# A change to a kernel

A Trainium2 kernel in raw Bass. Each change is traced through the code before it is run; then its result is given, and at the end why.

## The inputs

From the reference program:

~~~python
kernel_name = 'mk_recurrent_d1_jaxref_r8_95ae8a'
_drawn_inputs = setup_inputs
def setup_inputs(seed: int=0):
    np.random.seed(seed)
    _w = jnp.asarray
    def _L0_attn_setup():
        import jax, jax.numpy as jnp
        import numpy as np
        D_MODEL, N_HEADS, LATENT, ROPE = (512, 128, 64, 64)
        HEAD_DIM = D_MODEL // N_HEADS
        B, S = (2, 128)
        key = jax.random.key(seed)
        ks = jax.random.split(key, 9)
        def w(k, i, o):
            return jax.random.normal(k, (i, o), dtype=jnp.float32) * (1.0 / np.sqrt(i))
        return {'x': jax.random.normal(ks[0], (B, S, D_MODEL), dtype=jnp.float32), 'Wq_down': w(ks[1], D_MODEL, LATENT), 'Wq_up': w(ks[2], LATENT, N_HEADS * HEAD_DIM), 'Wq_rope': w(ks[3], D_MODEL, N_HEADS * ROPE), 'Wkv_down': w(ks[4], D_MODEL, LATENT), 'Wk_up': w(ks[5], LATENT, N_HEADS * HEAD_DIM), 'Wv_up': w(ks[6], LATENT, N_HEADS * HEAD_DIM), 'Wk_rope': w(ks[7], D_MODEL, ROPE), 'Wo': w(ks[8], N_HEADS * HEAD_DIM, D_MODEL)}
    _L0_attn_in = _L0_attn_setup()
    def _L0_ffn_setup():
        import jax, jax.numpy as jnp
        import numpy as np
        LORA_SCALING = 1.0 / 2.0
        def _qlora_linear(x, wq, A, B):
            w = jnp.tile(wq, (1, 4))
            base = x @ w.T
            lora = x @ A.T @ B.T
            return base + lora * LORA_SCALING
        key = jax.random.key(seed)
        ks = jax.random.split(key, 10)
        d, h, r = (512, 1376, 2)
        return {'x': jax.random.normal(ks[0], (16, 1, d), dtype=jnp.float32), 'w1q': jax.random.normal(ks[1], (h, d // 4), dtype=jnp.float32) * 0.02, 'a1': jax.random.normal(ks[2], (r, d), dtype=jnp.float32) * 0.02, 'b1': jax.random.normal(ks[3], (h, r), dtype=jnp.float32) * 0.02, 'w3q': jax.random.normal(ks[4], (h, d // 4), dtype=jnp.float32) * 0.02, 'a3': jax.random.normal(ks[5], (r, d), dtype=jnp.float32) * 0.02, 'b3': jax.random.normal(ks[6], (h, r), dtype=jnp.float32) * 0.02, 'w2q': jax.random.normal(ks[7], (d, h // 4), dtype=jnp.float32) * 0.02, 'a2': jax.random.normal(ks[8], (r, h), dtype=jnp.float32) * 0.02, 'b2': jax.random.normal(ks[9], (d, r), dtype=jnp.float32) * 0.02}
    _L0_ffn_in = _L0_ffn_setup()
    _d = {'L0_attn_x': _L0_attn_in['x'], 'L0_attn_Wq_down': _L0_attn_in['Wq_down'], 'L0_attn_Wq_up': _L0_attn_in['Wq_up'], 'L0_attn_Wq_rope': _L0_attn_in['Wq_rope'], 'L0_attn_Wkv_down': _L0_attn_in['Wkv_down'], 'L0_attn_Wk_up': _L0_attn_in['Wk_up'], 'L0_attn_Wv_up': _L0_attn_in['Wv_up'], 'L0_attn_Wk_rope': _L0_attn_in['Wk_rope'], 'L0_attn_Wo': _L0_attn_in['Wo'], 'L0_ffn_w1q': _L0_ffn_in['w1q'], 'L0_ffn_a1': _L0_ffn_in['a1'], 'L0_ffn_b1': _L0_ffn_in['b1'], 'L0_ffn_w3q': _L0_ffn_in['w3q'], 'L0_ffn_a3': _L0_ffn_in['a3'], 'L0_ffn_b3': _L0_ffn_in['b3'], 'L0_ffn_w2q': _L0_ffn_in['w2q'], 'L0_ffn_a2': _L0_ffn_in['a2'], 'L0_ffn_b2': _L0_ffn_in['b2']}
    _x0 = _d['L0_attn_x']
    _d['L0_attn_x'] = jax.random.normal(jax.random.fold_in(jax.random.key(seed), 1), (8, 256, 512), dtype=_x0.dtype)
    del _x0
    return _d
def setup_inputs(seed=0):
    import zlib
    import numpy as np
    out = dict(_drawn_inputs(seed))
    spreads = {}
    factors = {}
    for name, (base, spread) in spreads.items():
        noise = np.random.default_rng([zlib.crc32(name.encode()), seed]).standard_normal(out[name].shape)
        drawn = base * np.exp(spread * noise) if base else spread * noise
        out[name] = jnp.asarray(drawn.astype(out[name].dtype))
    for name, factor in factors.items():
        out[name] = (out[name] * factor).astype(out[name].dtype)
    return out
~~~

## The kernel

This version passes the check below. Parts that the changes do not touch are left out, as marked.

~~~python
import concourse.bass as bass
from concourse import mybir
# ... lines 3 to 8 stand in the diff
B, S, D = 8, 256, 512
T = B * S
H, HD, LAT, ROPE = 128, 4, 64, 64
KD = D // 128
GH, SH = 16, 4
G, NS = H // GH, GH // SH
PH = 2
G2 = H // (PH * NS)
NBP = B // 2
NT = G2 * NBP
SCALE = float(HD + ROPE) ** -0.5
FF = 1376
RANK = 2
FB = FF // 4
FR = [128, 128, FB - 256]
CH = 512
NC = T // CH
NE = 13
# ... lines 27 to 33 stand in the diff
        if offset:
            ctx.enter_context(nc.sbuf_tensor(f"below_{tensors[0][0]}", [128, offset // 4], F32))
        return [ctx.enter_context(nc.sbuf_tensor(name, shape, dt)) for name, shape, dt in tensors]
# ... lines 37 to 47 left out
        self.ct_lo, self.w_ready = ct_lo, w_ready
        self.proj_done = sem("proj_done")
        self.ct_in = [sem(f"ct_in{s}") for s in range(NS)]
        self.st_done = sem("st_done")
        self.av_done = sem("av_done")
        self.o_evac = sem("o_evac")
        self.o_stored = sem("o_stored")
# ... lines 55 to 57 left out
def hold(eng, passed, semaphore, value):
    eng.wait_ge(semaphore, value)
    eng.sem_inc(passed, 1)
def wait(eng, semaphore, value):
    if not (isinstance(value, int) and value <= 0):
        eng.wait_ge(semaphore, value)
def load_w(sp, w_stage, wq_rope, g, s, w_staged):
    sp.dma_start(w_stage[:, s % 2, :, :],
                 wq_rope[bass.ds(g // 2, 1), s].rearrange("o p (k a n) -> (o p) k a n", k=KD, a=2)
                 [:, :, bass.ds(g % 2, 1), :].rearrange("p k a n -> p k (a n)")).then_inc(w_staged[s % 2], 16)
def tiles_stored(eng, stored, tiles):
    for i in range(NST):
        uses = [u // NST + 1 for u in tiles if u % NST == i]
        if uses:
            eng.wait_ge(stored[i], 16 * max(uses))
def load_c(sp, c_dram, c_in, g, bp, c_loaded):
# ... lines 74 to 90 stand in the diff
    top = ExitStack()
    with top:
        def sb(ctx, name, shape, dt=F32):
            return ctx.enter_context(nc.sbuf_tensor(name, shape, dt))
        def sem(name):
            return top.enter_context(nc.semaphore(name))
        passed = sem("passed")
        stored = [sem(f"tile_stored{i}") for i in range(NST)]
        c_loaded = sem("c_loaded")
        ct_hi = sem("ct_hi")
        ct_lo = sem("ct_lo")
        ct_copy = sem("ct_copy")
        w_staged = [sem(f"w_staged{s}") for s in range(2)]
        w_hi = sem("w_hi")
        w_ready = sem("w_ready")
        pre = PreambleSemaphores(sem)
        at_sems = AttentionSemaphores(sem, ct_lo, w_ready)
        lora_raw, = region(nc, AT_KX, ("lora_raw", [64, T], F32))
        xs_sum, mk, own = region(nc, AT_P + 4 * NST * CH, ("xs_sum", [128, 2, CH // 128, 128], F32), ("mk", [128, 8], F32),
# ... lines 110 to 115 stand in the diff
            xl = sb(room, "xl", [128, KD, T], F32R)
            probs = sb(room, "probs", [128, NS, 2, 2, PH * S])
            w_stage = sb(room, "w_stage", [128, 2, KD, PH * ROPE])
            wh = sb(room, "wh", [128, NS, KD, PH * ROPE], F32R)
# ... lines 120 to 122 left out
            ident = sb(room, "ident", [128, 128])
            kc = sb(room, "kc", [128, T], F32R)
            krlh = sb(room, "krlh", [128, T], F32R)
            c_in = sb(room, "c_in", [128, CH])
            first = project_inputs(nc, sb, sem, passed, x_tok, wq_down, wkv_down, wk_rope, a1T, a3T, wv_up, wq_up, wk_up, v_dram, c_dram, s_dram,
# ... lines 128 to 134 stand in the diff
        block = top.enter_context(nc.Block())
# ... lines 136 to 165 left out
def project_inputs(nc, sb, sem, passed, x_tok, wq_down, wkv_down, wk_rope, a1T, a3T, wv_up, wq_up, wk_up, v_dram, c_dram, s_dram,
                   xh, xl, kc, krlh, c_in, ident, w_stage, wh, wl, wq_rope, w_staged, w_hi, w_ready, probs, stage,
                   stored, c_loaded, ct_hi, ct_lo, ct_copy, lora_raw, pre, mk, own, xn_even, xs_sum):
    NTL = CH // 128
    krh = kc[0:64, :]
    x_in = probs[:, :, :, :, :].rearrange("p a b c n -> p (a b c n)").rearrange("p (t d) -> p t d", d=D)
    ctx = ExitStack()
    with ctx:
# ... lines 174 to 180 left out
        cs = sb(ctx, "cs", [128, 2, CH], F32R)
# ... lines 182 to 480 left out
        def tensor(pe):
# ... lines 482 to 509 left out
            for c in range(NC):
# ... lines 511 to 515 left out
                wait(pe, pre.lora_raw_done, c)
# ... lines 517 to 521 left out
                for n in range(NE if c + 1 < NC else LATE[1][0]):
                    if n % 2 == 1 and n < 2 * NTL and c + 1 < NC:
                        transpose(c + 1, n // 2)
# ... lines 525 to 531 stand in the diff
    with ctx:
        slot1 = sb(ctx, "slot1", [128, NS, PH, 2, S], F32R)
        slot2 = sb(ctx, "slot2", [128, NS, PH, 2, S], F32R)
# ... lines 535 to 545 stand in the diff
        sx = ctx.enter_context(nc.psum_tensor("sx", [128, 2, 512], F32))
        pj = ctx.enter_context(nc.psum_tensor("pj", [128, 2 * S], F32))
        ob = ctx.enter_context(nc.psum_tensor("ob", [128, 2, S], F32))
        def bank(k):
            return ob[:, :, :].rearrange("p a n -> p (a n)") if k % 2 else pj[:, :]
# ... lines 551 to 556 stand in the diff
        s2_done = sem("s2_done")
        k_ready = at_sems.k_ready
        ct_in = at_sems.ct_in
# ... lines 560 to 563 left out
        mrow_ready = sem("mrow_ready")
# ... lines 565 to 570 stand in the diff
        o_evac = at_sems.o_evac
        o_stored = at_sems.o_stored
        class At:
            def __init__(self, g, first, last):
                self.g, self.first, self.last = g, first, last
            def live(self, k):
                return (k >= 0 or not self.first) and (k < STEPS or not self.last)
            def step(self, k):
# ... lines 579 to 584 stand in the diff
                body(at, k)
                head(eng, k)
            with eng.Fori(1, G2 - 1) as g:
# ... lines 588 to 594 left out
        def load_content(sp, at, k, heads=PH):
# ... lines 596 to 616 left out
        def sync(sp, head, tail):
# ... lines 618 to 622 left out
            def load_v(at, k):
# ... lines 624 to 628 left out
                sp.dma_start(v_it[:, bp % 2, :, :],
                             v_dram[bp * CH:(bp + 1) * CH, bass.ds(at.g * (PH * NS * HD), PH * NS * HD)]
                             .rearrange("(n p) d -> p n d", p=128)).then_inc(v_loaded, 16)
            def next_content(at, k):
# ... lines 633 to 635 left out
                load_c(sp, c_dram, c_in, at.g if bp else at.g + 1, bp, c_loaded)
            def store_o(at, k):
                bp = (k // NS) % NBP
                g = at.g if k >= 0 else at.g - 1
# ... lines 640 to 647 stand in the diff
            def body(at, k):
                if k % 2 and at.live(k - 3) and not (at.last and k > STEPS):
                    max_rows(at, k - 3)
                if at.live(k) and k < STEPS:
# ... lines 652 to 673 left out
        def gpsimd(pool, head, tail):
# ... lines 675 to 677 left out
            def body(at, k):
                s, u = k % NS, at.step(k)
                if at.live(k) and k < STEPS:
# ... lines 681 to 690 left out
                    if s == 2 and at.live(k + 2):
                        hold(pool, passed, k_ready, u + 1)
                        copies(k // NS + 1, at.turn(k) + 1)
# ... lines 694 to 713 stand in the diff
                for i in (1, 3):
                    nc.gpsimd.tensor_copy(c[:, i, :], c[:, 0, :]).then_inc(ct_copy, 1)
# ... lines 716 to 726 stand in the diff
                pads(s)
            pool.wait_ge(slot_zeroed, 2)
            pool.wait_ge(k1_filled, 2)
            pool.wait_ge(pre.krh_done, NC)
            groups(pool, body, head, tail)
        def scalar(act, head, tail):
            def content_hi(parity, t):
                act.wait_ge(c_loaded, 32 * (t + 1))
                nc.scalar.activation(content[parity % 2][:, 0, :], c_in[64:128, :], ACT.Copy).then_inc(ct_hi, 1)
            def body(at, k):
# ... lines 737 to 763 left out
                if at.live(k - 4) and k - 4 < STEPS:
                    exponentials(at, k - 4, 0)
                    if ending and k == STEPS + 1:
                        max_row(at, k - 3, sx[0:16, 0, 0:128])
                        p = (k - 3) // 2
                        act.wait_ge(mrow_ready, at.g * (STEPS // 2) + p + 1)
# ... lines 770 to 782 stand in the diff
                    refill(at.g, 3)
# ... lines 784 to 796 stand in the diff
            groups(act, body, head, tail)
        def vector(dve, head, tail):
            def content_lo(parity, t):
                c = content[parity % 2]
                dve.wait_ge(ct_hi, t + 1)
                nc.vector.tensor_tensor(c[:, 2, :], c_in[64:128, :], c[:, 0, :], ALU.subtract).then_inc(ct_lo, 1)
# ... lines 803 to 808 left out
            def body(at, k):
                if at.live(k - 2) and k - 2 < STEPS:
                    maxima(at, k - 2, 1)
                if at.live(k - 1) and k <= STEPS:
                    s = (k - 1) % NS
                    for e in range(PH):
                        dve.wait_ge(qh_done, 2 * at.step(k) + e - 1)
                        nc.vector.tensor_tensor(slot2[64:128, s, e, :, :],
                                                bank(k - 1)[64 * e:64 * e + 64, :].rearrange("p (a n) -> p a n", a=2),
# ... lines 818 to 824 stand in the diff
                        if at.last:
                            tail(dve, k, True)
# ... lines 827 to 832 stand in the diff
                s, v = k % NS, at.step(k)
# ... lines 834 to 853 stand in the diff
                if k % NS and k < 3 * NS and (k > NS or not at.first):
                    pe.wait_ge(o_evac, at.turn(k))
                if at.first and k == 0:
                    last = nc.tensor.transpose(row, mx[:, 0, :].bitcast(F32), ident[:, :])
                else:
                    if at.first and k == 2:
                        pe.wait_ge(unit_ready, 1)
                    last = nc.tensor.matmul(row, mx[:, (k // 2) % 2, :], unit[:, :], start=True, stop=True)
                last.then_inc(mt_done, 1)
# ... lines 863 to 868 stand in the diff
                        pe.wait_ge(pre.krh_copied, 16 * NC)
                    pe.wait_ge(mrow_in[s // 2], 16 * (at.turn(k) + 1))
                if at.live(k - 1):
                    pe.wait_ge(exp_done, 2 * v - 1 + kt)
# ... lines 873 to 928 left out
            def turn(at, k):
                for i in range(NS):
                    values(at, k + i, 0 if i else NS)
# ... lines 932 to 952 left out
def finish(nc, sb, at_sems, passed, sem, x_tok, xh, xl, lora, lora_raw, mk, ident, stored, s_dram, o_dram, r_dram, wo, w1qT, b1T, w3qT, b3T,
           w2qT, a2T, b2T, out_tok):
    NR = len(FR)
    NI = CH // 128
    MT = 11
# ... lines 958 to 960 left out
    x_raw_h, = region(nc, 0, ("x_raw_h", [128, KD, T], F32))
    a2, = region(nc, AT_A2, ("a2", [128, NR, 4, 32], F32))
    lora_hi, = region(nc, AT_CIN, ("lora_hi", [64, CH], F32R))
    den1 = [region(nc, at, (f"den1_{n}", [128, CH], F32))[0] for n, at in enumerate((AT_CIN, AT_KC + NR * CH * 4))]
    b13, b13_hi = region(nc, AT_W, ("b13", [128, 768], F32R), ("b13_hi", [128, 256], F32R))
    b13_raw, = region(nc, AT_W, ("b13_raw", [128, 768], F32))
    den, num = region(nc, AT_W + 4096, ("den", [128, KD, CH], F32), ("num", [128, KD, CH], F32))
    s_raw, sh = region(nc, AT_P, ("s_raw", [128, T], F32), ("sh", [128, T], F32R))
    sl, = region(nc, AT_P, ("sl", [128, T], F32R))
# ... lines 970 to 975 stand in the diff
# ... lines 976 to 987 left out
    with banks:
        up1, ap0, ap1, yp0, gp1, up0, gp0, zp = [
            banks.enter_context(nc.psum_tensor(name, [128, CH], F32))
# ... lines 991 to 1000 left out
    s_loaded = [sem(f"s_loaded{c}") for c in range(NC)]
    sh_done = sem("sh_done")
    sl_done = sem("sl_done")
# ... lines 1004 to 1020 left out
    den_loaded = sem("den_loaded")
    recip = sem("recip")
# ... lines 1023 to 1028 stand in the diff
    ol_done = sem("ol_done")
# ... lines 1030 to 1034 left out
    zh_done = sem("zh_done")
    z_done = sem("z_done")
# ... lines 1037 to 1045 left out
    def starting(c):
        return c == 0
    def ending(c):
        return c == NC - 1
# ... lines 1050 to 1057 stand in the diff
        for kt in range(KD):
            sp.dma_start(den[:, kt, :], r_dram[c % 2, 32 * kt:32 * kt + 32, :].unsqueeze(1).broadcast_to([32, HD, CH])
                         ).then_inc(den_spread, 16)
# ... lines 1061 to 1076 stand in the diff
            r = 32 * (2 * w + half)
# ... lines 1078 to 1082 left out
            for j in (0, 2) if half == 0 else (1,):
                lo = 3 * FB + 256 + 32 * j
                sp.dma_start(b13_rows[:, j // 2, 352:352 + PIECE[j]], src[:, lo:lo + PIECE[j]]
                             .unsqueeze(0).broadcast_to([LR // RANK, RANK, PIECE[j]])).then_inc(b_loaded, 16)
        if k in (5, 9):
# ... lines 1088 to 1093 left out
                         src[:, 3 * FB + 256:3 * FB + 320].rearrange("p (j f) -> p j f", j=2)).then_inc(w13_loaded[w], 16)
# ... lines 1095 to 1101 stand in the diff
            store_recip(sp, 0)
# ... lines 1103 to 1109 stand in the diff
                             a2T.rearrange("(j p) n -> p j n", j=4)[128 * r:128 * r + FR[r], :, :]).then_inc(a2_loaded, 16)
# ... lines 1111 to 1114 left out
        if k in (11, 13):
            sp.wait_ge(ab2_zero, 2)
            for j in range(2):
                row = 32 * (j + k - 11)
                sp.dma_start(b2_raw[row:row + 3 * RANK], blocks(b2T).unsqueeze(0).broadcast_to([3, RANK, 4, 128])).then_inc(b2_loaded, 16)
        if k == 16:
            sp.wait_ge(at_sems.proj_done, projected(15))
            load_num(sp, 0)
            for landed in at_sems.ct_in:
                sp.wait_ge(landed, 48 * NT)
            for row in (0, 32):
                sp.dma_start(lora[64 + row:64 + row + LR, :].bitcast(F32), lora[row:row + LR, :].bitcast(F32)).then_inc(lora_copied, 16)
# ... lines 1127 to 1139 stand in the diff
                sp.dma_start(xt[:, i % 2, :], x_tok[:, c * NI + i, :]).then_inc(xt_loaded[i % 2], 16)
            wait(sp, res_done, c * NI)
            load_xt(0)
            load_xt(1)
            if c + 1 < NC:
# ... lines 1145 to 1147 left out
                if c + 2 < NC:
# ... lines 1149 to 1154 stand in the diff
                        hs = slice(half * (CH // 2), (half + 1) * (CH // 2))
# ... lines 1156 to 1162 left out
                if i == 1 and c + 2 < NC:
                    sp.wait_ge(recip, c + 3)
# ... lines 1165 to 1171 stand in the diff
            sp.wait_ge(out_stored[i], 16 * (NC * NI // 2 + i))
    def pool_tail(pool, k):
        if k == 1:
            pool.wait_ge(at_sems.w_ready, NS * G2)
            nc.gpsimd.memset(b13_raw[:, :], 0.0).then_inc(b_zero, 1)
        if k in (4, 8):
# ... lines 1178 to 1184 stand in the diff
            pool.wait_ge(a2_loaded, 16 * NR)
# ... lines 1186 to 1197 stand in the diff
                if ending(c) and i == NI - 1:
                    break
# ... lines 1200 to 1214 stand in the diff
    def act_tail(act, k, waiting=False):
        if waiting:
            if k == 16:
                weight_o_hi(act, 1)
                act.wait_ge(w2_loaded, 16 * NR)
                for r in range(NR):
                    nc.scalar.activation(blocks(w2h[0:FR[r], r, :]), w2_raw[r][0:FR[r]], ACT.Copy).then_inc(w2_hi, 1)
                act.wait_ge(b2_loaded, 16 * 4)
# ... lines 1223 to 1228 stand in the diff
            wait(act, b_done, i)
            nc.scalar.activation(b13_hi[:, :], b13_raw[:, 256 * i:256 * i + 256], ACT.Copy, scale=0.5).then_inc(b_hi_done, 1)
        if k in (8, 12):
            w = k // 4 - 2
            act.wait_ge(w13_loaded[w], 48)
            for j in (0, 2):
                nc.scalar.activation(weight(xh, w)[:, j:j + 2, :], weight(x_raw, w)[:, j:j + 2, :],
                                     ACT.Copy).then_inc(w13_hi, 1)
# ... lines 1237 to 1278 left out
    def vector_head(dve, k, waiting=False):
        if waiting and k in (8, 12):
            for c in (0, 1) if k == 8 else (2, 3):
                cs = slice(c * CH, (c + 1) * CH)
                wait(dve, lora_done, c)
                nc.vector.tensor_copy(lora_hi[:, :], lora_raw[:, cs]).then_inc(lora_hi_done, 1)
# ... lines 1285 to 1292 stand in the diff
        nc.vector.tensor_tensor(wol[:, j:j + 2, :], wo_raw[:, j:j + 2, :], woh[:, j:j + 2, :],
# ... lines 1294 to 1299 stand in the diff
            if k == 16:
                weight_o_lo(dve, 0)
            return
        if k in (11, 14, 17):
            i = k // 3 - 3
            cs = slice(256 * i, 256 * i + 256)
            dve.wait_ge(b_hi_done, i + 1)
            nc.vector.tensor_scalar(b13_raw[:, cs], b13_raw[:, cs], mk[:, 2:3], None, ALU.mult).then_inc(b_masked, 1)
# ... lines 1308 to 1330 left out
    def vector_rest(dve):
# ... lines 1332 to 1362 left out
        def chunk(c):
# ... lines 1364 to 1388 left out
            wait(dve, z_done, c)
            nc.vector.tensor_copy(zh[:, :], zp[:, :]).then_inc(zh_done, 1)
            dve.wait_ge(zh_done, c + 1)
            wait(dve, y_done, c * NI)
            nc.vector.scalar_tensor_tensor(out=z[:, :], in0=zh[:, :], scalar=mk[:, 4:5], in1=zp[:, :],
                                           op0=ALU.mult, op1=ALU.add).then_inc(z_done, 1)
            for i in range(NI):
                if ending(c) and i == NI - 1:
# ... lines 1397 to 1400 left out
                if i < 2:
                    wait(dve, out_stored[i % 2], 16 * (c * (NI // 2)))
# ... lines 1403 to 1414 left out
        cs = slice(c * CH, (c + 1) * CH)
# ... lines 1416 to 1432 left out
    def tensor_rest(pe):
# ... lines 1434 to 1532 left out
        for c in range(NC):
# ... lines 1534 to 1540 stand in the diff
def kernel(**inputs):
# ... lines 1542 to 1555 left out
        elif name in ("Wq_up", "Wk_up"):
# ... lines 1557 to 1569 left out
~~~

## The check

Each version is built for the chip and then run in the instruction-level simulator with its race detector on. The run must end, and the outputs must be finite and agree with the reference within bounds. A version can fail by a data race, a semaphore race, a deadlock, NaN or inf, wrong values, a read of memory that it has not written, or a refusal by the build. The simulator fills memory that was never written with NaN and refuses most reads of bytes that still belong to an earlier tile.

## Change 1, to the kernel above

~~~diff
--- before.py
+++ after.py
@@ -3,6 +3,8 @@
 from contextlib import ExitStack
 F32 = mybir.dt.float32
 F32R = mybir.dt.float32r
+F16 = mybir.dt.float16
+BF16 = mybir.dt.bfloat16
 ALU = mybir.AluOpType
 ACT = mybir.ActivationFunctionType
 AX = mybir.AxisListType
@@ -27,7 +29,11 @@
 NST = 6
 EPS = 1e-5
 LATE = {1: (8, 9), 2: (10, 11), 3: (12,)}
-AT_PROBS, AT_W, AT_P, AT_KC, AT_CIN, AT_SLOTS, AT_KX, AT_A2 = 65536, 98304, 118784, 136192, 152576, 154624, 195584, 211200
+AT_PROBS, AT_W, AT_P, AT_KC, AT_CIN, AT_SLOTS, AT_KX, AT_A2 = 65536, 98304, 118784, 136192, 152576, 154624, 195584, 210336
+SPLIT_FROM = 2 * NS
+ROWS = 32
+NV, NL = 2 * HD + 2, 6 * HD + 2
+SHIFT = 46.0
 def region(nc, offset, *tensors):
     ctx = ExitStack()
     with ctx:
@@ -74,17 +80,12 @@
     for a in range(2):
         sp.dma_start(c_in[64 + 32 * a:96 + 32 * a, :],
                      c_dram[a, bass.ds(32 * g, 32), bp * CH:(bp + 1) * CH]).then_inc(c_loaded, 16)
-def load_attention(sp, o_dram, dst, n, c, loaded):
-    for kt in range(KD):
-        sp.dma_start(dst[:, kt, :],
-                     o_dram[4 * kt:4 * kt + 4, :, bass.ds(c * CH, CH)]
-                     .rearrange("g (e r) n -> (g e) r n", e=PH)[:, 16 * n:16 * n + 16, :]).then_inc(loaded, 16)
 def attn_ffn_layer(nc, x, wq_down, wq_up, wq_rope, wkv_down, wk_up, wv_up, wk_rope, wo,
                    w1qT, a1T, b1T, w3qT, a3T, b3T, w2qT, a2T, b2T, out):
     v_dram = nc.dram_tensor("v_scratch", [T, H * HD], F32, kind="Internal").ap()
     c_dram = nc.dram_tensor("c_scratch", [2, H * HD, T], F32, kind="Internal").ap()
     s_dram = nc.dram_tensor("s_scratch", [128, T], F32, kind="Internal").ap()
-    o_dram = nc.dram_tensor("o_scratch", [G2, 64, T], F32, kind="Internal").ap()
+    o_dram = nc.dram_tensor("o_scratch", [G2, PH, 2, ROWS, T], F32, kind="Internal").ap()
     r_dram = nc.dram_tensor("r_scratch", [2, H, CH], F32, kind="Internal").ap()
     x_tok = x.rearrange("b s d -> (b s) d").rearrange("(n p) d -> p n d", p=128)
     out_tok = out.rearrange("b s d -> (b s) d").rearrange("(n p) d -> p n d", p=128)
@@ -110,6 +111,8 @@
                                  ("own", [128, 2], F32))
         xn_even, = region(nc, AT_KX + 4 * T, ("xn_even", [128, CH // 128, D], F32))
         unit, = region(nc, AT_KC - 512, ("unit", [128, 128], F32R))
+        pf, = region(nc, AT_P, ("pf", [128, 4, 2, PH * S], F32))
+        pw, = region(nc, AT_PROBS, ("pw", [128, NS, 2, 2, 2, PH * S], F16))
         room = ExitStack()
         with room:
             xh = sb(room, "xh", [128, KD, T], F32R)
@@ -128,7 +131,7 @@
                            xh, xl, kc, krlh, c_in, ident, w_stage, wh, wl, wq_rope, w_staged, w_hi, w_ready, probs, stage,
                            stored, c_loaded, ct_hi, ct_lo, ct_copy, lora_raw, pre, mk, own, xn_even, xs_sum)
             parts = attention(nc, sb, sem, at_sems, passed, xh, xl, kc, krlh, c_in, probs, w_stage, wh, wl, wq_rope,
-                              w_staged, w_hi, w_ready, ident, unit, v_dram, c_dram, o_dram, stored, c_loaded, ct_hi, ct_lo,
+                              w_staged, w_hi, w_ready, ident, unit, pf, pw, v_dram, c_dram, o_dram, stored, c_loaded, ct_hi, ct_lo,
                               ct_copy, pre, *first[5:])
         ends = finish(nc, sb, at_sems, passed, sem, x_tok, xh, xl, parts[5], lora_raw, mk, ident, stored, s_dram, o_dram, r_dram, wo, w1qT, b1T, w3qT,
                       b3T, w2qT, a2T, b2T, out_tok)
@@ -525,7 +528,7 @@
                     raise_up(pe, c, n)
         return sync, gpsimd, scalar, vector, tensor, store_tile, empty_tile, raise_up
 def attention(nc, sb, sem, at_sems, passed, xh, xl, kc, krlh, c_in, probs, w_stage, wh, wl, wq_rope, w_staged, w_hi,
-              w_ready, ident, unit, v_dram, c_dram, o_dram, stored, c_loaded, ct_hi, ct_lo, ct_copy, pre, store_tile, empty_tile, raise_up):
+              w_ready, ident, unit, pf, pw, v_dram, c_dram, o_dram, stored, c_loaded, ct_hi, ct_lo, ct_copy, pre, store_tile, empty_tile, raise_up):
     KC = 64 + 3 * HD * PH
     STEPS = NBP * NS
     ctx = ExitStack()
@@ -535,11 +538,13 @@
         k1 = sb(ctx, "k1", [128, NS, 2, S], F32R)
         kx = sb(ctx, "kx", [128, T], F32R)
         v_it = sb(ctx, "v_it", [128, 2, 4, PH * NS * HD])
-        vx = sb(ctx, "vx", [128, NS, 4, PH, 32])
+        va0 = sb(ctx, "va0", [128, NS, 2, PH, NL])
+        va1 = sb(ctx, "va1", [128, NS, 2, PH, NV])
         mx = sb(ctx, "mx", [128, 2, 16], F32R)
         mrow = sb(ctx, "mrow", [16, 2, 128], F32R)
-        o_sb = sb(ctx, "o_sb", [128, S])
+        o_sb = sb(ctx, "o_sb", [128, 2, S])
         warm = sb(ctx, "warm", [128, 8])
+        vb = sb(ctx, "vb", [128, NS, 4, PH, NL], BF16)
         content = [c[64:128, :].rearrange("p (i n) -> p i n", i=4) for c in (kc, kx)]
         krh = kc[0:64, :]
         st = ctx.enter_context(nc.psum_tensor("st", [128, 2, 2, PH * S], F32))
@@ -551,6 +556,7 @@
         slot_zeroed = sem("slot_zeroed")
         k1_filled = sem("k1_filled")
         vx_filled = sem("vx_filled")
+        FILLS = 3 * (NS + 1)
         proj_done = at_sems.proj_done
         qh_done = sem("qh_done")
         ql_done = at_sems.ql_done
@@ -565,6 +571,9 @@
         mrow_in = at_sems.mrow_in
         st_done = at_sems.st_done
         exp_done = sem("exp_done")
+        hi_done = sem("hi_done")
+        lo_done = [sem(f"lo_done{kt}") for kt in range(2)]
+        v_step = sem("v_step")
         v_loaded = sem("v_loaded")
         vx_ready = sem("vx_ready")
         av_done = at_sems.av_done
@@ -579,6 +588,10 @@
                 return self.g * STEPS + k
             def turn(self, k):
                 return self.g * NBP + k // NS
+            def split(self, k):
+                return k < 0 if self.last else k >= SPLIT_FROM or not self.first
+            def parts(self, k):
+                return self.step(k) - SPLIT_FROM + 1
         def groups(eng, body, head, tail):
             at = At(0, True, False)
             for k in range(STEPS):
@@ -640,8 +653,9 @@
                 hold(sp, passed, o_evac, at.turn(k) + 1)
                 for h in range(2):
                     b = 2 * bp + h
-                    sp.dma_start(o_dram[bass.ds(g, 1), :, b * S:(b + 1) * S].rearrange("a p n -> (a p) n"),
-                                 o_sb[64 * h:64 * h + 64, :]).then_inc(o_stored, 16)
+                    for q in range(2):
+                        sp.dma_start(o_dram[bass.ds(g, 1), :, q, :, b * S:(b + 1) * S].rearrange("a e p n -> (a e) p n"),
+                                     o_sb[64 * h:64 * h + 64, q, :]).then_inc(o_stored, 16)
             def stage_w(g, s, ready):
                 hold(sp, passed, w_ready, ready)
                 load_w(sp, w_stage, wq_rope, g, s, w_staged)
@@ -694,20 +708,53 @@
                         hold(pool, passed, ct_copy, 2 * at.turn(k) + 4)
                 if at.live(k - 4) and k - 4 < STEPS:
                     kk = k - 4
-                    if at.live(kk - NS):
-                        hold(pool, passed, av_done, u - 7)
-                    elif kk == 0:
-                        pool.wait_ge(vx_filled, NS + 1)
-                    if s == 0:
-                        hold(pool, passed, v_loaded, 16 * (at.turn(kk) + 1))
-                    nc.gpsimd.tensor_copy(
-                        vx[:, s, :, :, 4 * s:4 * s + 4],
-                        v_it[:, (kk // NS) % 2].rearrange("p n (e s r) -> p n e s r", e=PH, s=NS)[:, :, :, s, :]
-                    ).then_inc(vx_ready, 1)
+                    if at.split(kk):
+                        if s == 1:
+                            planes(at, kk - 1)
+                    else:
+                        whole(at, kk)
+                if at.live(k - 1) and k <= STEPS:
+                    hold(pool, passed, qh_done, 2 * u)
+                    nc.gpsimd.tensor_copy(slot2[0:64, (k - 1) % NS], slot1[0:64, (k - 1) % NS]).then_inc(s2_done, 1)
+                if at.live(k - 4) and at.split(k - 4):
+                    hold(pool, passed, hi_done, 2 * at.parts(k - 4) - 1)
+                    nc.gpsimd.tensor_tensor(pw[:, s, 0, 1], pf[:, 2 * (k % 2)], pw[:, s, 0, 0],
+                                            ALU.subtract).then_inc(lo_done[0], 1)
                 if k in (13, 14, 15) and not at.last:
                     refill(at.g + 1, k - 13)
                 if k == 0 and not at.first:
                     refill(at.g, 3)
+            def whole(at, k):
+                s, u = k % NS, at.step(k)
+                if at.live(k - NS):
+                    hold(pool, passed, av_done, u - 3)
+                elif k == 0:
+                    pool.wait_ge(vx_filled, FILLS)
+                if s == 0:
+                    hold(pool, passed, v_loaded, 16 * (at.turn(k) + 1))
+                v = [v_it[:, (k // NS) % 2].rearrange("p (h t) (e s r) -> p t h e s r", t=2, e=PH, s=NS)[:, t, :, :, s, :]
+                     for t in range(2)]
+                lo = HD * (s % 2)
+                nc.gpsimd.tensor_copy(va0[:, s, :, :, lo:lo + HD], v[0])
+                nc.gpsimd.tensor_copy(va1[:, s, :, :, lo:lo + HD], v[1]).then_inc(vx_ready, 1)
+            def planes(at, k):
+                first = 8 * (at.turn(k) - SPLIT_FROM // NS)
+                hold(pool, passed, v_loaded, 16 * (at.turn(k) + 1))
+                hold(pool, passed, av_done, at.step(k))
+                left = v_it[:, (k // NS) % 2].rearrange("p n (e a b r) -> p b a n e r", e=PH, a=2, b=2)
+                kept = vb[:, :, :, :, :].rearrange("p (a b) n e c -> p b a n e c", b=2)
+                for n, at_col in enumerate((0, NV, NV + 2 * HD)):
+                    for b in range(2):
+                        lo = at_col + HD * b
+                        ins = nc.gpsimd.tensor_copy(kept[:, b, :, :, :, lo:lo + HD], left[:, b])
+                        ins.then_inc(v_step if n < 2 else vx_ready, 1 if n < 2 else 2)
+                    if n < 2:
+                        hold(pool, passed, v_step, first + 4 * n + 2)
+                        for b in range(2):
+                            lo = at_col + HD * b
+                            nc.gpsimd.tensor_tensor(left[:, b], left[:, b], kept[:, b, :, :, :, lo:lo + HD],
+                                                    ALU.subtract).then_inc(v_step, 1)
+                        hold(pool, passed, v_step, first + 4 * n + 4)
             def copies(parity, t):
                 c = content[parity % 2]
                 hold(pool, passed, ct_hi, t + 1)
@@ -716,11 +763,15 @@
             def refill(g, s):
                 hold(pool, passed, w_hi, g * NS + s + 1)
                 nc.gpsimd.tensor_tensor(wl[:, s], w_stage[:, s % 2], wh[:, s], ALU.subtract).then_inc(w_ready, 1)
-            nc.gpsimd.memset(vx[:, :, :, :, :], 0.0).then_inc(vx_filled, 1)
-            pool.wait_ge(vx_filled, 1)
-            for s in range(NS):
-                nc.gpsimd.memset(vx[:, s, :, :, 16 + 4 * s:20 + 4 * s], 1.0).then_inc(vx_filled, 1)
-            pool.wait_ge(vx_filled, NS + 1)
+            stationary = (va0, va1, vb)
+            for t in stationary:
+                nc.gpsimd.memset(t[:, :, :, :, :], 0.0).then_inc(vx_filled, 1)
+            pool.wait_ge(vx_filled, 3)
+            for t in stationary:
+                for s in range(NS):
+                    one = 2 * HD + s % 2
+                    nc.gpsimd.memset(t[:, s, :, :, one:one + 1], 1.0).then_inc(vx_filled, 1)
+            pool.wait_ge(vx_filled, FILLS)
             pool.wait_ge(pre.kr_done, NC)
             pool.wait_ge(pre.xn_ready, T // 128)
             for s in range(2):
@@ -770,13 +821,15 @@
                         act.dma_start(slot1[KC:KC + 1, 2 * (p % 2):2 * (p % 2) + 2, :, :, :].bitcast(F32),
                                       mrow[:, p % 2, :].bitcast(F32)).then_inc(mrow_in[p % 2], 16)
                     exponentials(at, k - 4, 1)
+                    if at.split(k - 4):
+                        rounded(at, k - 4)
                 if s == (2 if at.first and k < NS else 0) and k < STEPS and at.live(k + NS):
                     content_hi(k // NS + 1, at.turn(k) + 1)
                 if s == 0 and at.live(k - 5):
                     act.wait_ge(av_done, at.step(k) - 4)
                     if at.live(k - 5 - NS):
-                        act.wait_ge(o_stored, 32 * at.turn(k - 5))
-                    nc.scalar.activation(o_sb[:, :], ob[:, 0, :], ACT.Copy).then_inc(o_evac, 1)
+                        act.wait_ge(o_stored, 64 * at.turn(k - 5))
+                    nc.scalar.activation(o_sb[:, :, :], ob[:, :, :], ACT.Copy).then_inc(o_evac, 1)
                 if k in (13, 14, 15) and not at.last:
                     refill(at.g + 1, k - 13)
                 if k == 0 and not at.first:
@@ -784,13 +837,27 @@
             def max_row(at, k, row):
                 p = k // 2
                 act.wait_ge(mt_done, at.g * (STEPS // 2) + p + 1)
-                nc.scalar.activation(mrow[:, p % 2, :], row, ACT.Copy).then_inc(mrow_ready, 1)
+                nc.scalar.activation(mrow[:, p % 2, :], row, ACT.Copy, bias=-SHIFT).then_inc(mrow_ready, 1)
             def exponentials(at, k, kt):
                 v = at.step(k)
-                if kt == 0 and at.live(k - NS):
-                    act.wait_ge(av_done, v - 3)
+                if at.split(k):
+                    dst = pf[:, 2 * (k % 2) + kt]
+                    if at.first and k == SPLIT_FROM:
+                        tiles_stored(act, stored, range(NC * NE))
+                    if not at.first or k >= SPLIT_FROM + 2:
+                        act.wait_ge(lo_done[kt], at.parts(k) - 2)
+                else:
+                    dst = probs[:, k % NS, kt]
+                    if kt == 0 and at.live(k - NS):
+                        act.wait_ge(av_done, v - 3)
                 act.wait_ge(st_done, 2 * v + kt + 1)
-                nc.scalar.activation(probs[:, k % NS, kt], st[:, kt], ACT.Exp, scale=SCALE).then_inc(exp_done, 1)
+                nc.scalar.activation(dst, st[:, kt], ACT.Exp, scale=SCALE).then_inc(exp_done, 1)
+            def rounded(at, k):
+                v = at.step(k)
+                act.wait_ge(av_done, v - 3)
+                for kt in range(2):
+                    act.wait_ge(exp_done, 2 * v + kt + 1)
+                    nc.scalar.activation(pw[:, k % NS, kt, 0], pf[:, 2 * (k % 2) + kt], ACT.Copy).then_inc(hi_done, 1)
             def refill(g, s):
                 act.wait_ge(w_staged[s % 2], 32 * g + 16 * (s // 2) + 16)
                 nc.scalar.activation(wh[:, s], w_stage[:, s % 2], ACT.Copy).then_inc(w_hi, 1)
@@ -818,7 +885,6 @@
                                                 slot1[0:64, s, e, :, :], ALU.subtract).then_inc(ql_done, 1)
                     if k % NS:
                         maxima(at, k - 1, 0)
-                    nc.vector.tensor_copy(slot2[0:64, s], slot1[0:64, s]).then_inc(s2_done, 1)
                     if k % NS == 0:
                         if at.first:
                             head(dve, k, True)
@@ -827,6 +893,10 @@
                         maxima(at, k - 1, 0)
                 if k % NS == (2 if at.first and k < NS else 0) and k < STEPS and at.live(k + NS):
                     content_lo(k // NS + 1, at.turn(k) + 1)
+                if at.live(k - 4) and at.split(k - 4):
+                    dve.wait_ge(hi_done, 2 * at.parts(k - 4))
+                    nc.vector.tensor_tensor(pw[:, k % NS, 1, 1], pf[:, 2 * (k % 2) + 1], pw[:, k % NS, 1, 0],
+                                            ALU.subtract).then_inc(lo_done[1], 1)
             groups(dve, body, head, tail)
         def tensor(pe, head, tail):
             def values(at, k, steps=1):
@@ -834,20 +904,28 @@
                 if steps:
                     pe.wait_ge(exp_done, 2 * (v + steps))
                     pe.wait_ge(vx_ready, v + steps)
+                    if at.split(k):
+                        for done in lo_done:
+                            pe.wait_ge(done, at.parts(k + steps - 1))
                 if at.first and k == 0:
-                    pe.wait_ge(vx_filled, NS + 1)
+                    pe.wait_ge(vx_filled, FILLS)
                 if at.last and k == 3 * NS:
                     pe.wait_ge(o_evac, at.turn(k))
                 elif s == 0:
                     pe.wait_ge(ql_done, 2 * v + 4 * NS)
                 for kt in range(2):
-                    for h in range(2):
-                        for e in range(PH):
-                            j = 32 * (PH * h + e)
-                            last = nc.tensor.matmul(ob[j:j + 32, 0, :], vx[:, s, 2 * h + kt, e, :],
-                                                    probs[:, s, kt, h, e * S:(e + 1) * S],
-                                                    start=(s == 0 and kt == 0), stop=(s == NS - 1 and kt == 1),
-                                                    tile_position=(0, j))
+                    for part in range(2) if at.split(k) else (None,):
+                        for h in range(2):
+                            for e in range(PH):
+                                j = 32 * (PH * h + e)
+                                if part is None:
+                                    v_part, p = (va0, va1)[kt][:, s, h, e, :], probs[:, s, kt, h, e * S:(e + 1) * S]
+                                else:
+                                    v_part, p = vb[:, s, 2 * h + kt, e, :], pw[:, s, kt, part, h, e * S:(e + 1) * S]
+                                m = NV if part is None and kt else NL
+                                last = nc.tensor.matmul(ob[j:j + m, s // 2, :], v_part, p,
+                                                        start=(s % 2 == 0 and kt == 0 and not part),
+                                                        stop=(s % 2 == 1 and kt == 1 and part != 0), tile_position=(0, j))
                 last.then_inc(av_done, 1)
             def transpose_maxima(at, k, row):
                 pe.wait_ge(red_done, 2 * at.step(k) + 4)
@@ -863,6 +941,8 @@
             def scores(at, k, kt):
                 s, v = k % NS, at.step(k)
                 b = 2 * ((k // NS) % NBP)
+                if kt == 0:
+                    pe.wait_ge(s2_done, v + 1)
                 if kt == 0 and k % 2 == 0:
                     if at.first and k == 0:
                         pe.wait_ge(pre.krl_done, NC)
@@ -970,6 +1050,7 @@
     hh, hl, zh = region(nc, AT_KC, ("hh", [128, NR, CH], F32R), ("hl", [128, NR, CH], F32R), ("zh", [128, CH], F32R))
     hid, hsum, gate, gt, res = region(nc, AT_SLOTS, ("hid", [128, NR, 4, CH], F32), ("hsum", [128, 2, CH], F32),
                                       ("gate", [128, 2, CH], F32), ("gt", [128, 2, CH], F32), ("res", [128, 2, CH], F32))
+    spare_tile, = region(nc, AT_CIN - 2048, ("spare_tile", [128, CH], F32))
     spare, = region(nc, AT_KX - 2048, ("spare", [128, 8], F32))
     oh, ol = region(nc, AT_PROBS, ("oh", [128, 2, KD, CH], F32R), ("ol", [128, 2, KD, CH], F32R))
     xt, z = region(nc, AT_KX + 4 * T, ("xt", [128, 2, CH], F32), ("z", [128, CH], F32R))
@@ -1023,6 +1104,8 @@
     r_stored = sem("r_stored")
     den_spread = sem("den_spread")
     num_loaded = sem("num_loaded")
+    num_done = sem("num_done")
+    part_loaded = [sem(f"part_loaded{i}") for i in range(4)]
     xt_loaded = [sem(f"xt_loaded{i}") for i in range(2)]
     on_done = sem("on_done")
     oh_done = sem("oh_done")
@@ -1050,8 +1133,8 @@
     def projected(k):
         return (G2 - 1) * NBP * NS + k + 1
     def load_den(sp, c):
-        sp.dma_start(den1[int(c == 1)][:, :], o_dram[:, :, c * CH:(c + 1) * CH].rearrange("g (e n s r) t -> (g e) n s r t", e=PH, n=2, r=HD)
-                     [:, 1, :, 0, :]).then_inc(den_loaded, 16)
+        sp.dma_start(den1[int(c == 1)][:, :], o_dram[:, :, :, 2 * HD:NV, c * CH:(c + 1) * CH]
+                     .rearrange("g e q i t -> (g e q) i t")).then_inc(den_loaded, 16)
     def store_recip(sp, c):
         sp.dma_start(r_dram[c % 2], den1[int(c == 1)][:, :]).then_inc(r_stored, 16)
     def spread_den(sp, c):
@@ -1061,16 +1144,31 @@
     def load_num(sp, c):
         for kt in range(KD):
             sp.dma_start(num[:, kt, :],
-                         o_dram[4 * kt:4 * kt + 4, :, c * CH:(c + 1) * CH]
-                         .rearrange("g (e r) n -> (g e) r n", e=PH)[:, 0:16, :]).then_inc(num_loaded, 16)
-    def sync_head(sp, k):
+                         o_dram[4 * kt:4 * kt + 4, :, :, 0:2 * HD, c * CH:(c + 1) * CH]
+                         .rearrange("g e q r n -> (g e q) r n")).then_inc(num_loaded, 16)
+    def num_part(c, n):
+        ring = [x_raw_h[:, 3, 3 * CH:], spare_tile[:, :]]
+        if c == 0:
+            ring += [gt[:, 0, :], gt[:, 1, :]]
+        return ring[n % len(ring)], len(ring)
+    def load_num_part(sp, c, n):
+        tile, tiles = num_part(c, n)
+        wait(sp, num_done, (c * 2 * KD + n - tiles + 1) if n >= tiles else 0)
+        kt, row = n % KD, NV + 2 * HD * (n // KD)
+        sp.dma_start(tile, o_dram[4 * kt:4 * kt + 4, :, :, row:row + 2 * HD, c * CH:(c + 1) * CH]
+                     .rearrange("g e q r n -> (g e q) r n")).then_inc(part_loaded[n % tiles], 16)
+    def parts_landed(c, n):
+        tiles = num_part(c, n)[1]
+        before = 0 if c == 0 else (2 if n % tiles < 4 else 0) + (c - 1) * KD
+        return part_loaded[n % tiles], 16 * (before + n // tiles + 1)
+    def sync_tail(sp, k):
         if k == 5:
             tiles_stored(sp, stored, range(NC * NE))
+            sp.wait_ge(at_sems.av_done, NS * (NT - NBP))
         if k in (5, 6, 8, 9):
             c = (5, 6, 8, 9).index(k)
             cs = slice(c * CH, (c + 1) * CH)
             sp.dma_start(s_raw[:, cs], s_dram[:, cs]).then_inc(s_loaded[c], 16)
-    def sync_tail(sp, k):
         if k in (2, 3, 6, 7):
             w, half = k % 2, k // 4
             src = (b1T, b3T)[w]
@@ -1095,7 +1193,7 @@
             sp.dma_start(raw[:, 2, 352:352 + PIECE[2]], src[:, 3 * FB + 320:4 * FB]).then_inc(w13_loaded[w], 16)
         if k == 11:
             sp.wait_ge(at_sems.ct_lo, NT)
-            sp.wait_ge(at_sems.o_stored, 32 * (NT - 3))
+            sp.wait_ge(at_sems.o_stored, 64 * (NT - 3))
             load_den(sp, 0)
         if k == 14:
             sp.wait_ge(recip, 1)
@@ -1103,7 +1201,7 @@
         if k == 13:
             sp.wait_ge(at_sems.proj_done, projected(11))
             sp.dma_start(wo_raw, wo.rearrange("(k p) n -> p k n", p=128)).then_inc(wo_loaded, 16)
-        if k == 3:
+        if k == 7:
             sp.wait_ge(ab2_zero, 1)
             for r in range(NR):
                 sp.dma_start(a2[0:FR[r], r, :, 0:RANK],
@@ -1127,13 +1225,17 @@
         if k == 17:
             sp.wait_ge(at_sems.mrow_in[1], 16 * NT)
             sp.wait_ge(at_sems.k_ready, NS * NT)
-            sp.wait_ge(at_sems.o_stored, 32 * (NT - 2))
+            sp.wait_ge(at_sems.o_stored, 64 * (NT - 2))
             load_den(sp, 1)
             sp.wait_ge(r_stored, 16)
             spread_den(sp, 0)
         if k == 18:
             sp.wait_ge(recip, 2)
             store_recip(sp, 1)
+        if k == 19:
+            sp.wait_ge(at_sems.st_done, 2 * NS * NT)
+            for n in range(2 * KD):
+                load_num_part(sp, 0, n)
     def sync_rest(sp):
         def chunk(c):
             def load_xt(i):
@@ -1149,6 +1251,8 @@
                     load_den(sp, c + 2)
                 sp.wait_ge(ol_done, (c + 1) * KD)
                 load_num(sp, c + 1)
+                for n in range(2 * KD):
+                    load_num_part(sp, c + 1, n)
             for i in range(NI):
                 if ending(c) and i == NI - 1:
                     for half in range(2):
@@ -1165,7 +1269,7 @@
                     sp.wait_ge(den_spread, (c + 1) * 16 * KD)
                     store_recip(sp, c + 2)
         sp.wait_ge(at_sems.av_done, NS * NT)
-        sp.wait_ge(at_sems.o_stored, 32 * NT)
+        sp.wait_ge(at_sems.o_stored, 64 * NT)
         for c in range(NC):
             chunk(c)
         for i in range(2):
@@ -1178,7 +1282,8 @@
             w = k // 4 - 1
             pool.wait_ge(at_sems.proj_done, projected(4 * w + 3))
             nc.gpsimd.memset(x_raw[:, :, w * CH + FB:w * CH + 384], 0.0).then_inc(pad_zero, 1)
-        if k == 2:
+        if k == 6:
+            pool.wait_ge(at_sems.av_done, NS * (NT - NBP))
             nc.gpsimd.memset(a2[:, :, :, :], 0.0).then_inc(ab2_zero, 1)
         if k == 9:
             nc.gpsimd.memset(b2_raw, 0.0).then_inc(ab2_zero, 1)
@@ -1186,12 +1291,22 @@
             for n in (1, 2):
                 nc.gpsimd.tensor_copy(a2[:, :, :, RANK * n:RANK * (n + 1)], a2[:, :, :, 0:RANK]).then_inc(a2_done, 1)
     def pool_rest(pool):
+        def summed(c):
+            pool.wait_ge(num_loaded, (c + 1) * 16 * KD)
+            for n in range(2 * KD):
+                if n >= KD:
+                    pool.wait_ge(num_done, c * 2 * KD + n - KD + 1)
+                pool.wait_ge(*parts_landed(c, n))
+                nc.gpsimd.tensor_tensor(num[:, n % KD, :], num[:, n % KD, :], num_part(c, n)[0],
+                                        ALU.add).then_inc(num_done, 1)
         def normalise(c, kt):
             if kt == 0:
-                pool.wait_ge(num_loaded, (c + 1) * 16 * KD)
                 pool.wait_ge(den_spread, (c + 1) * 16 * KD)
+            pool.wait_ge(num_done, (2 * c + 1) * KD + kt + 1)
             nc.gpsimd.tensor_tensor(num[:, kt, :], num[:, kt, :], den[:, kt, :], ALU.mult).then_inc(on_done, 1)
         def chunk(c):
+            if c + 1 < NC:
+                summed(c + 1)
             for i in range(NI):
                 if c + 1 < NC:
                     normalise(c + 1, i)
@@ -1200,15 +1315,11 @@
                 pool.wait_ge(xt_loaded[i % 2], 16 * (c * (NI // 2) + i // 2 + 1))
                 pool.wait_ge(prod_done, c * NI + i + 1)
                 nc.gpsimd.tensor_tensor(res[:, i % 2, :], res[:, i % 2, :], xt[:, i % 2, :], ALU.add).then_inc(res_done, 1)
+        summed(0)
         for kt in range(KD):
             normalise(0, kt)
         for c in range(NC):
             chunk(c)
-    def act_head(act, k):
-        if k in (6, 7, 10, 11):
-            c = (6, 7, 10, 11).index(k)
-            act.wait_ge(s_loaded[c], 16)
-            nc.scalar.activation(sh[:, c * CH:(c + 1) * CH], s_raw[:, c * CH:(c + 1) * CH], ACT.Copy).then_inc(sh_done, 1)
     def weight_o_hi(act, n):
         act.wait_ge(wo_loaded, 16)
         nc.scalar.activation(woh[:, 2 * n:2 * n + 2, :], wo_raw[:, 2 * n:2 * n + 2, :], ACT.Copy).then_inc(wo_hi, 1)
@@ -1223,6 +1334,10 @@
                 act.wait_ge(at_sems.k_ready, NS * NT)
                 nc.scalar.activation(hh[:, 0, :], b2_raw, ACT.Copy, scale=0.5).then_inc(b2_hi, 1)
             return
+        if k in (6, 7, 10, 11):
+            c = (6, 7, 10, 11).index(k)
+            act.wait_ge(s_loaded[c], 16)
+            nc.scalar.activation(sh[:, c * CH:(c + 1) * CH], s_raw[:, c * CH:(c + 1) * CH], ACT.Copy).then_inc(sh_done, 1)
         if k in (9, 13, 15):
             i = (9, 13, 15).index(k)
             act.wait_ge(b_loaded, 16 * 10)
@@ -1285,8 +1400,6 @@
                 dve.wait_ge(lora_hi_done, c + 1)
                 nc.vector.scalar_tensor_tensor(out=lora[0:64, cs], in0=lora_hi[:, :], scalar=mk[0:64, 0:1],
                                                in1=lora_raw[:, cs], op0=ALU.mult, op1=ALU.add).then_inc(lora_done, 1)
-                dve.wait_ge(sh_done, c + 1)
-                nc.vector.tensor_tensor(sl[:, cs], s_raw[:, cs], sh[:, cs], ALU.subtract).then_inc(sl_done, 1)
     def weight_o_lo(dve, n):
         j = 2 * n
         dve.wait_ge(wo_hi, n + 1)
@@ -1294,6 +1407,11 @@
                                 ALU.subtract).then_inc(wo_lo, 1)
     def vector_tail(dve, k, waiting=False):
         if waiting:
+            if k in (8, 12):
+                for c in (0, 1) if k == 8 else (2, 3):
+                    cs = slice(c * CH, (c + 1) * CH)
+                    dve.wait_ge(sh_done, c + 1)
+                    nc.vector.tensor_tensor(sl[:, cs], s_raw[:, cs], sh[:, cs], ALU.subtract).then_inc(sl_done, 1)
             if k == 12:
                 dve.wait_ge(den_loaded, 16)
                 nc.vector.reciprocal(den1[0][:, :], den1[0][:, :]).then_inc(recip, 1)
@@ -1534,7 +1652,7 @@
             chunk(c)
     def nothing(eng, k):
         pass
-    return ((sync_head, sync_tail, sync_rest), (nothing, pool_tail, pool_rest), (act_head, act_tail, act_rest),
+    return ((nothing, sync_tail, sync_rest), (nothing, pool_tail, pool_rest), (nothing, act_tail, act_rest),
             (vector_head, vector_tail, vector_rest), (nothing, tensor_tail, tensor_rest))
 _INS = ["x", "Wq_down", "Wq_up", "Wq_rope", "Wkv_down", "Wk_up", "Wv_up", "Wk_rope", "Wo"]
 _FFN = ["w1q", "a1", "b1", "w3q", "a3", "b3", "w2q", "a2", "b2"]
~~~

### Trace

1. Hunks in order.
 - Constants: F16/BF16, AT_A2 = 210336, SPLIT_FROM = 8, ROWS = 32, NV = 10, NL = 26, SHIFT = 46.
 - `o_dram` becomes [G2, 2, 2, 32, T]. `pf` aliases AT_P; `pw` aliases `probs`.
 - Buffers: `vx` is replaced by `va0`, `va1`, `vb`; `o_sb` doubles.
 - Semaphores added: `hi_done`, `lo_done[2]`, `v_step`, later `num_done`, `part_loaded[4]`.
 - Pool: `whole`, `planes`, the low half for kt=0, and the slot2 copy taken from DVE.
 - ACT: shifted row, exp into `pf`, `rounded`, wider evacuation. DVE: low half for kt=1.
 - PE: values in two halves of `ob`; `s2_done` wait in `scores`.
 - Finish: head work moves to tails, `o_stored` counts double, and numerator parts are summed on Pool.

2. Bytes. The slots and k1 end at 154624+16384+16384+8192 = 195584 = AT_KX. `kx` ends at 203776 and `v_it` at 204800. `va0` (4·2·2·26·4 = 1664) ends at 206464, `va1` (640) at 207104, `mx` at 207232, `mrow` at 208256, `o_sb` at 210304, `warm` at 210336 and `vb` (1664) at 212000. The Trainium skill gives about 208 KiB = 212992 usable per partition, so it fits. AT_A2 equals the end of `warm`. `a2` takes 1536 bytes and lies inside `vb`.

3. Aliases. `pw[:, s]` is 2·2·2·512·2 = 8192 bytes, the size of `probs[:, s]`, so slots coincide. `pf` is 16384 bytes and ends at 135168, exactly where `mk` begins (131072+4096). The stage tiles beneath it are guarded by `tiles_stored(act, stored, range(NC * NE))` at k=8 of group 0. Where LATE tiles are emptied is left out.

4. Does `a2` or `s_raw` overwrite live data? In the last group `split` holds only for k<0, so its own steps use `va0`, `va1` and `probs`. Both the memset at tail 6 and the load at tail 5 wait `av_done >= NS*(NT-NBP)` = 240 = 15·16, every split step. PE waited both `lo_done` for those, so the `pf` reads are finished too.

5. Pool counters, first split turn (turn 2, k=8): body 13 has s=1 and calls `planes(at, 8)` with first=0. v_step goes 2, 4, 6, 8 against waits 2, 4, 6, 8; `vx_ready` gains 2+2 = 4. The next turn has first=8. PE wants v+4 for a turn. At a group boundary, body 1 has kk=-3 and plans turn 4g-1 with `v_it` index (-1)%2 = 1, the right parity. Last group k=1 still takes planes(-4); from kk=0 `whole` resumes.

6. `whole` increments only on the `va1` copy. Is `va0` covered? The Trainium skill says a core starts N+1 as soon as it finishes its share of N, and completion needs all eight cores. The second completion therefore implies the first on every core. PE then reads after `vx_ready`.

7. `pf` reuse: exp at kk waits `lo_done[kt] >= parts-2`, the step with the same kk%2. `rounded` waits `av_done >= v-3`, the previous user of that `pw` slot. hi_done is 2 per step; Pool waits 2·parts-1 and DVE 2·parts. First use parts=1 gives 1 and 2. Middle example parts=5 gives 9 and 10.

8. Deadlock from the slot2 move? Pool copies for step k-1 in body k, behind `whole` or `planes`. `planes` in body T+5 needs av_done ≥ T. PE `scores(T+4)` needs that copy. `scores(T+1)` already needs exp(T), and the unsplit exp(T) waits av_done for T-4. ACT body T+4 also waits for all of the previous turn before it evacuates. The values turn itself needs lo_done(T-1), issued in Pool and DVE bodies T+3. No cycle appears in the printed waits. Step 15 is copied in body 16 by `k <= STEPS`.

9. Is slot2[0:64] overwritten early? The copy waits `qh_done >= 2u`, after slot1 was rewritten, which itself had to follow the older scores. The new `s2_done >= v+1` wait orders the read.

10. PSUM. `ob` is one 2 KiB bank; s//2 picks a half. The start at s=2 clears the quadrant's bits for the whole bank, but half 0 ended at s=1 and data is not cleared. Each (h,e) has its own quadrant. Part 1 never starts; `not None` starts the whole path. For kt=1 unsplit, m=10 adds only rows 0..9; rows 10..25 hold zeros from `va0`. Rows 26..31 are evacuated unwritten by values, but `bank(k)` for odd k had covered the bank, and finish reads only rows below 26.

11. Values. Columns: plane 1 at 4·(s%2), ones at 8+s%2, planes 2 and 3 at 10 and 18. `row = NV + 2*HD*(n//KD)` reads 10 and 18. Denominator rows 8:10 in order (g e q i) make the head s=2q+i, matching `"p (a b)..."`. Fp16 high plus low carries numerator and denominator alike. If `mrow` is the subtracted maximum, the shift 46·0.1213 = 5.6 peaks near 265, far below fp16's limit. The opposite sign would leave peaks near 0.004, still resolved finely enough.

12. Operands. `left[:, b]` has dims a, n, e, r, where n and e merge (32 = 2·16); in `vb`, 52 = 2·26 merges too, leaving three free dims. The Trainium skill does not say whether bf16 stationary may meet fp16 moving; both are 2-byte floats. DMA shapes [2,32,256] against [64,256] have equal counts.

13. Stores: four DMAs of 16 per turn = 64; the waits read 64·turn, 64·(NT-3), 64·(NT-2), 64·NT. Chunk 0 needs turn 60, i.e. 61 stores = NT-3.

14. Numerator parts. c=0 has four tiles: n=4 waits num_done 1, n=7 waits 4. Semaphores reach 32 each. c=1 has two tiles: n=2 waits 8+1, parts_landed gives 16·(2+0+1) = 48 for n=0, then 64. For n<2 the reuse is covered by `ol_done`, which follows every normalise. Normalise waits (2c+1)·4+kt+1, the second add of that kt. `summed(c+1)` on Pool and SP's part loads alternate without a cycle. `spare_tile` starts at 150528, the end of `zh`; `gt` and it follow `st_done >= 512`. The other users of the `x_raw_h` corner are left out.

15. New overlap: `z` covers 207872..209920, now over `o_sb` 208256..210304. The last store's DMA still reads `o_sb`. SP waits `o_stored >= 64*NT` before `chunk(0)`. Whether DVE's first `z` write follows something SP issued after that (the den load for chunk 2, for example) lies in omitted lines.

16. Moved head work: `sh` at ACT tails 6, 7, 10, 11 follows SP tails 5, 6, 8, 9; `sl` at waiting tails 8 and 12 needs sh_done 2 and 4. The a2 zero at 6 precedes its load at 7, and the b2 zero at 9 still makes 2.

17. Weighing: no printed line fails. The riskiest new access is Pool's `vb` rewrite, closed by `hold(pool, passed, av_done, at.step(k))`. Residual risk sits in `z` over `o_sb` and in the mixed 16-bit matmul. The forecast is that it passes.

Verdict before the run: it passes the check (chance of passing: 68 in 100).

### Result

The version failed with a data race.

~~~text
RaceCondition: Single-core race (core 0)
WRITE(z) without proper synchronization with prior op READ(o_sb) that updates o_stored to 4048, but this WRITE only waited on o_stored >= 4032. The prior op is SDMA packets on HWDGE queue of SP (qSPDynamicHW) engines 0,1 (#1529 on engine 0).
Prior Instruction I-1088 :  SP DMACopy out=[dt.float32@o_scratch_set+3933696:[[131072, 2], [2048, 32], [1, 256]]] in=[dt.float32@o_sb_set:[[512, 64], [1, 1], [1, 256]]] queue=qSPDynamicHW mode=Copy oob_is_err=True cce_op=AluOpType.bypass single_packet=False ant_dge_precooked=False  update:S[o_stored]+=16
Current Instruction I-4900 : DVE TensorScalarPtr wait:S[zh_done]>=1 out=[dt.float32r@z_set:[[512, 128], [1, 512]]] in=[dt.float32r@zh_set:[[512, 128], [1, 512]], dt.float32@mk_set+4:[[8, 128], [1, 1]], dt.float32@zp_set:[[512, 128], [1, 512]]] op0=AluOpType.mult reverse0=False op1=AluOpType.add reverse1=False apply_transpose=False is_tensor_scalar_addr=False is_scalar_tensor_tensor=True is_tensor_tensor_scan=False negate_second_output=False  update:S[z_done]++1
~~~

## Trying a fix

Step 15 found it. The SP DMACopy reading `o_sb` raises `o_stored` to 4048; DVE's `z` write is ordered only after 4032 = 64·63, turn 62's stores. Doubling `o_sb` created the overlap. DVE must wait for 64·NT = 4096 before that write, since SP's wait does not bind it.

~~~diff
--- before.py
+++ after.py
@@ -1509,4 +1509,5 @@
             dve.wait_ge(zh_done, c + 1)
             wait(dve, y_done, c * NI)
+            dve.wait_ge(at_sems.o_stored, 64 * NT)
             nc.vector.scalar_tensor_tensor(out=z[:, :], in0=zh[:, :], scalar=mk[:, 4:5], in1=zp[:, :],
                                            op0=ALU.mult, op1=ALU.add).then_inc(z_done, 1)
~~~

All 256 stores of 16 make 4096, so the wait covers every read of `o_sb`, both planes included, and no later increment exists to race with it. The stores depend on attention work that DVE has already issued, so no cycle arises, and no space changes. The remaining risk is a fault behind this one: the numerator parts of later chunks reuse `spare_tile` and a corner of `x_raw_h` whose other users are partly left out. Chance of passing: 77 in 100.

The patched version passed the check.

The run confirms the race cured; the patched version was not run on a chip. "Doubling `o_sb` created the overlap" is false: by size alone it would have started at 210048, past `z`'s end at 209920. `va0` and `va1` take 1792 bytes less than `vx` and pull it back. `z` overlaps both planes, so all four stores of the last turn must be awaited. That no cycle arises rests partly on lines left out, such as the order of the last stores on SP; the passing run bears it out.

## Why change 1 failed

The smaller value buffers set the fault off. Before the change `vx` took 4096 bytes, and `o_sb` started at 210048, past the end of `z` at 209920. `va0` and `va1` take 1664 + 640 = 2304 bytes, so `o_sb` now starts at 208256, inside `z`. The old layout was the protection, and no DVE wait on the stores had been needed.

The ordering that reached DVE likely came from ACT, whose last evacuation waits for `64 * at.turn(k - 5)`, one turn short of the total.

By the Trainium skill's DMA rules, only the full completion increment shows that a transfer is finished. A chip therefore has the same unordered read and write, and a late store would put `z` bytes into `o_dram` (not run).

The trace in hindsight. Step 15 found the exact pair, `z` over `o_sb`, read by the last store. It then left the pair open, citing a possible order through SP in lines not printed, and step 17 turned "no printed line fails" into a pass.

The evidence leaned the other way. The diff rewrites the shown `o_stored` waits for the doubled count, and they sit on SP and ACT. It adds no `o_stored` wait on DVE although the overlap is new. Of the lines just before the write, `wait(dve, z_done, c)`, `dve.wait_ge(zh_done, c + 1)` and `wait(dve, y_done, c * NI)`, none names a store, and the first and the last are empty for c=0. SP's `sp.wait_ge(at_sems.o_stored, 64 * NT)` does not order DVE unless DVE waits, directly or by a chain of waits, for something SP issues later.

Step 17 also ranked the Pool rewrite of `vb` as the riskiest access, though it named the wait that closes it. A new overlap with no shown closing wait belonged above it.

To carry over. When buffers of one phase are resized and a later phase is placed over them by fixed offset, recompute each new overlap and demand that an engine whose compute instruction overwrites the old bytes be ordered, by its own wait, by a chain of waits that reaches it or, for its own earlier compute, by an explicit drain, after every last use of them, DMA reads included. A completion wait held by SP does not by itself order DVE.
